# A change to a kernel

A Trainium2 kernel in raw Bass. Each change is traced through the code before it is run; then its result is given, and at the end why.

## The inputs

From the reference program:

~~~python
kernel_name = 'mk_macaron_d1_jaxref_r8_bf0d4b'
_drawn_inputs = setup_inputs
def setup_inputs(seed: int=0):
    np.random.seed(seed)
    _w = jnp.asarray
    def _L0_attn_setup():
        import jax, jax.numpy as jnp
        import numpy as np
        DIM = 128
        HEADS = 16
        HEAD_DIM = 64
        WINDOW = 64
        key = jax.random.key(seed)
        ks = jax.random.split(key, 9)
        s = lambda fan_in: 1.0 / np.sqrt(fan_in)
        x = jax.random.normal(ks[0], (2, 256, DIM), dtype=jnp.float32)
        W1 = jax.random.uniform(ks[1], (DIM, DIM), jnp.float32, -s(DIM), s(DIM))
        b1 = jax.random.uniform(ks[2], (DIM,), jnp.float32, -s(DIM), s(DIM))
        W2 = jax.random.uniform(ks[3], (DIM, DIM), jnp.float32, -s(DIM), s(DIM))
        b2 = jax.random.uniform(ks[4], (DIM,), jnp.float32, -s(DIM), s(DIM))
        Wg = jax.random.uniform(ks[5], (3 * HEADS * HEAD_DIM, DIM), jnp.float32, -s(DIM), s(DIM))
        bg = jax.random.uniform(ks[6], (3 * HEADS * HEAD_DIM,), jnp.float32, -s(DIM), s(DIM))
        Wo = jax.random.uniform(ks[7], (DIM, HEADS * HEAD_DIM), jnp.float32, -s(HEADS * HEAD_DIM), s(HEADS * HEAD_DIM))
        bo = jax.random.uniform(ks[8], (DIM,), jnp.float32, -s(HEADS * HEAD_DIM), s(HEADS * HEAD_DIM))
        return {'x': x, 'W1': W1, 'b1': b1, 'W2': W2, 'b2': b2, 'Wg': Wg, 'bg': bg, 'Wo': Wo, 'bo': bo}
    _L0_attn_in = _L0_attn_setup()
    def _L0_ffn_setup():
        import jax, jax.numpy as jnp
        import numpy as np
        DIM = 128
        HIDDEN = 384
        SCALE = 1.0 / 127.0
        def _dequant(w_int, dtype):
            return w_int.astype(dtype) * jnp.asarray(SCALE, dtype)
        key = jax.random.key(seed)
        k_x, k_g, k_u, k_d = jax.random.split(key, 4)
        x = jax.random.normal(k_x, (4, 256, DIM), dtype=jnp.float32)
        w_gate = jax.random.randint(k_g, (HIDDEN, DIM), -127, 128, dtype=jnp.int32)
        w_up = jax.random.randint(k_u, (HIDDEN, DIM), -127, 128, dtype=jnp.int32)
        w_down = jax.random.randint(k_d, (DIM, HIDDEN), -127, 128, dtype=jnp.int32)
        return {'x': x, 'w_gate': w_gate, 'w_up': w_up, 'w_down': w_down}
    _L0_ffn_in = _L0_ffn_setup()
    _d = {'L0_attn_x': _L0_attn_in['x'], 'L0_attn_W1': _L0_attn_in['W1'], 'L0_attn_b1': _L0_attn_in['b1'], 'L0_attn_W2': _L0_attn_in['W2'], 'L0_attn_b2': _L0_attn_in['b2'], 'L0_attn_Wg': _L0_attn_in['Wg'], 'L0_attn_bg': _L0_attn_in['bg'], 'L0_attn_Wo': _L0_attn_in['Wo'], 'L0_attn_bo': _L0_attn_in['bo'], 'L0_ffn_w_gate': _L0_ffn_in['w_gate'], 'L0_ffn_w_up': _L0_ffn_in['w_up'], 'L0_ffn_w_down': _L0_ffn_in['w_down']}
    _x0 = _d['L0_attn_x']
    _d['L0_attn_x'] = jax.random.normal(jax.random.fold_in(jax.random.key(seed), 1), (4, 1024, 128), dtype=_x0.dtype)
    del _x0
    return _d
def setup_inputs(seed=0):
    import zlib
    import numpy as np
    out = dict(_drawn_inputs(seed))
    spreads = {}
    factors = {'L0_attn_W1': 8.0,
     'L0_attn_b1': 8.0,
     'L0_attn_W2': 8.0,
     'L0_attn_b2': 8.0,
     'L0_attn_Wg': 8.0,
     'L0_attn_bg': 8.0,
     'L0_attn_Wo': 8.0,
     'L0_attn_bo': 8.0}
    for name, (base, spread) in spreads.items():
        noise = np.random.default_rng([zlib.crc32(name.encode()), seed]).standard_normal(out[name].shape)
        drawn = base * np.exp(spread * noise) if base else spread * noise
        out[name] = jnp.asarray(drawn.astype(out[name].dtype))
    for name, factor in factors.items():
        out[name] = (out[name] * factor).astype(out[name].dtype)
    return out
~~~

## The kernel

This version passes the check below. Parts that the changes do not touch are left out, as marked.

~~~python
from contextlib import ExitStack
import concourse.bass as bass
from concourse import mybir
F32 = mybir.dt.float32
F32R = mybir.dt.float32r
BF16 = mybir.dt.bfloat16
I32 = mybir.dt.int32
ALU = mybir.AluOpType
ACT = mybir.ActivationFunctionType
AX = mybir.AxisListType
P = 128
BANK = 512
MASKED = -3.0e38
EPS = 1e-5
class Tally:
    def __init__(self, sem, events, step=1):
        self.sem, self.events, self.step = sem, list(events), step
        self.per_pass = len(self.events) * step
    def after(self, event, turn):
        return (turn + 1) * self.per_pass + (self.events.index(event) + 1) * self.step
    def before(self, event, turn):
        return turn * self.per_pass + (self.events.index(event) + 1) * self.step
def macaron(nc, x, w1t, b1, w2t, b2, wqkvt, bqk, bv, wot, bo, wgatet, wupt, wdownt, out):
    TOK, D = x.shape
    BATCH, N = 4, TOK // 4
    DH, WINDOW = 64, 64
    PAIRS = wot.shape[0] // P
    TURNS = BATCH * PAIRS
    HID = wgatet.shape[1]
    HB = HID // P
    FS = 1.0 / 127.0
    CH = 512
    CHUNKS = TOK // CH
    CT = CH // P
    assert D == P and N == 1024 and CH == BANK
    STEPS = N // P
# ... lines 37 to 42 left out
    T_LAG, PV_LAG = 3, 5
    HEADS = "AB"
    SCORE = (0, 2)
    TRANSPOSED = (4, 5)
    ATTEND = 6
    MISC = 7
    ATTEND_AT = {5: 0, 7: 1, 1: 2, 3: 3}
    OUTPUTS = {6: "o0", 0: "o1", 2: "o2", 4: "o3"}
    JOBS = {1: "v0", 2: "k0", 3: "v1", 4: "k1", 5: "q0", 6: "q1"}
    FIRST = {"k0": 4, "k1": 5, "q0": 6, "q1": 3}
    JOB_ORDER = list(JOBS.values())
    T_BANK = {"ln1": 1, "ln2": 7}
    DOWN = 0
    WORK = 7
    hidden_keys = [(q * P + WINDOW, w) for q, w in zip(at_step, width)]
    EARLY = [lo >= BANK for lo, _ in hidden_keys]
    with ExitStack() as ctx:
        def sb(name, shape, dt=F32):
            return ctx.enter_context(nc.sbuf_tensor(name, shape, dt))
        def sem(name):
            return ctx.enter_context(nc.semaphore(name))
# ... lines 64 to 71 left out
        bo_row = sb("bo_row", [1, P])
        ones_row = sb("ones_row", [1, P])
        bo_all = sb("bo_all", [P, P])
        wo_sb = sb("wo_sb", [P, PAIRS, P])
# ... lines 76 to 78 left out
        h_sb = sb("h_sb", [P, TOK])
        probs = [sb(f"probs{c}", [P, 2, width[c]]) for c in range(STEPS)]
# ... lines 81 to 84 left out
        recips = sb("recips", [P, STEPS, 2])
        qt = [[sb(f"qt{r}{s}", [P, N], F32R) for s in range(2)] for r in range(2)]
        kt = [[sb(f"kt{r}{s}", [P, N], F32R) for s in range(2)] for r in range(2)]
        wq_sb = sb("wq_sb", [P, PAIRS * P])
        vs = [sb(f"vs{r}", [P, STEPS, P]) for r in range(2)]
        ends = {c: sb(f"ends{c}", [P, 2 * DH]) for c in range(STEPS) if shared[c]}
        vh = sb("vh", [P, STEPS - 1, P])
        attn = sb("attn", [P, STEPS // 2, 2 * P])
        hslot = [sb(f"hslot{r}", [P, N]) for r in range(2)]
        wslot = [sb(f"wslot{r}", [P, 3, P]) for r in range(2)]
        bslot = [sb(f"bslot{r}", [P, 2]) for r in range(2)]
        LNS = ["ln1", "ln2"]
        xn = {"ln1": [sb(f"xn_ln1{k}", [P, CT, D]) for k in range(2)], "ln2": [sb("xn_ln2", [P, CT, D])]}
# ... lines 98 to 100 left out
        veps = {ln: sb(f"veps_{ln}", [P, CT]) for ln in LNS}
        mhalf = sb("mhalf", [P, CT])
        xth = [sb(f"xth{k}", [P, 2, CH], F32R) for k in range(2)]
        gated = sb("gated", [P, HB, CH])
        hidden = [probst[k][:].rearrange("p t q -> p (t q)")[:, 0:HB * CH].rearrange("p (j n) -> p j n", j=HB) for k in range(2)]
        x2t = sb("x2t", [P, CH])
        y1 = sb("y1", [P, CH])
        iload = probs[1][:].rearrange("p h n -> p (h n)").bitcast(I32)
        bvx = vs[0]
        banks = ctx.enter_context(nc.psum_tensor("banks", [P, 8, BANK], F32))
        ints_loaded = sem("ints_loaded")
        x_loaded = [sem(f"x_loaded{k}") for k in range(3)]
        loaded = sem("loaded")
# ... lines 114 to 117 left out
        bq_scaled = sem("bq_scaled")
        bvx_ready = sem("bvx_ready")
        bo_done = sem("bo_done")
        stored = sem("stored")
        idle = sem("idle")
        table = sem("table")
        class Phase:
            pass
        def phase(name, lns):
            t = Phase()
            T = lambda n, ev, step=1: Tally(sem(f"{name}_{n}"), ev, step)
            t.stat = {ln: T(f"stat_{ln}", [f"{s}{k}" for s in "sa" for k in range(CT)]) for ln in lns}
            t.rstd = {ln: T(f"rstd_{ln}", ["e", "r"]) for ln in lns}
            t.norm = {ln: T(f"norm_{ln}", [f"n{k}" for k in range(CT)] if ln == "ln1" else ["n3"]) for ln in lns}
            t.tr = {ln: T(f"tr_{ln}", ["t"]) for ln in lns}
            t.copied = {ln: T(f"copied_{ln}", ["c"]) for ln in lns}
            t.xlo = T("xlo", ["l"])
            t.gu = T("gu", [f"g{j}" for j in range(HB)] + [f"u{j}" for j in range(HB)])
            t.silu = T("silu", [f"g{j}" for j in range(HB)])
            t.hid = T("hid", [f"h{j}" for j in range(HB)])
            t.down = T("down", ["d"])
            t.x1 = T("x1", ["x"])
            t.biased = T("biased", ["b"])
            t.m1 = T("m1", ["m"])
            t.y1 = T("y1", ["y"])
            t.m2 = T("m2", ["m"])
            t.h = T("h", ["h"])
            return t
        pa, pd = phase("a", LNS), phase("d", LNS[:1])
        T = lambda n, ev, step=1: Tally(sem(n), ev, step)
        by_head = [f"{c}{h}" for c in range(STEPS) for h in HEADS]
# ... lines 149 to 156 left out
        def taker(c, g):
            return int(g == 2) if c % 2 else g % 2
# ... lines 159 to 161 left out
        proj_qk = T("proj_qk", ["k0", "k1", "q0", "q1"])
# ... lines 163 to 166 left out
        wo_done = T("wo_done", ["o0", "o1", "o2", "o3"])
        wo_added = T("wo_added", ["o0", "o1", "o2", "o3"])
        halves = T("halves", HEADS, 16)
        slots = T("slots", ["h", "w", "q", "b"], 16)
        credits = {
            "sync": [slots, halves],
            "vector": [masked, maxed, inverted, taken[1], v_done, wo_added, qk_done],
            "scalar": [exped, taken[0], attn_out, qk_high],
            "tensor": [scored, turned, attended, proj_qk, proj_v, wo_done],
            "gpsimd": [normed],
        }
        for t in (pa, pd):
            credits["vector"] += [*t.stat.values(), t.xlo, t.hid, t.x1]
            credits["gpsimd"] += [*t.rstd.values(), t.norm["ln1"], t.biased]
            credits["tensor"] += [*t.tr.values(), t.gu, t.down, t.m1, t.m2]
            credits["scalar"] += [*t.copied.values(), t.silu, t.y1, t.h]
        credits["vector"] += [pa.norm["ln2"]]
        def done(eng, tally, event, t):
            if t >= 0:
                eng.wait_ge(tally.sem, tally.after(event, t))
        def chunk(t):
            return slice(t * CH, (t + 1) * CH)
        def give_credits(eng, name):
            for t in credits[name]:
                eng.sem_inc(t.sem, t.per_pass)
        def half(h):
            return slice(DH * h, DH * h + DH)
        def back(i, c, lag):
            return (i, c - lag) if c >= lag else (i - 1, c - lag + STEPS)
        def two_back(i, c):
            p = c // 2
            return (p - 2, i) if p >= 2 else (p + 2, i - 1)
        def last_pair(i, p):
            return (p - 1, i) if p else (STEPS // 2 - 1, i - 1)
        def job_turn(job, i):
            return i + 1 if job[0] in "kq" else i - 1 if job in ("o1", "o2", "o3") else i
        def runs(job, carry, more):
            return more if job[0] in "kq" else carry or job not in ("o1", "o2", "o3")
        block = ctx.enter_context(nc.Block())
        @block.sync
        def _(sp):
# ... lines 208 to 210 left out
            x_parts = [slice(0, CT), slice(CT, 2 * CT), slice(2 * CT, TOK // P)]
            sp.dma_start(resident[:, x_parts[0], :], x_src[:, x_parts[0], :]).then_inc(x_loaded[0], 16)
            for dst, src in ((iload[:, 0:HID], wgatet), (iload[:, HID:2 * HID], wupt),
                             (iload[:, 2 * HID:3 * HID].rearrange("p (j n) -> p j n", j=HB), wdownt.rearrange("(j p) n -> p j n", p=P))):
                sp.dma_start(dst, src).then_inc(ints_loaded, 16)
            for k in (1, 2):
                sp.dma_start(resident[:, x_parts[k], :], x_src[:, x_parts[k], :]).then_inc(x_loaded[k], 16)
            for dst, src in (
                (w1_sb[:], w1t), (w2_sb[:], w2t), (b1_sb[:], b1), (b2_sb[:], b2),
                (bqk_sb[:], bqk.rearrange("p (g t) -> p g t", t=2)), (bv_sb[:], bv),
                (wo_sb[:], wot.rearrange("(g p) n -> p g n", p=P)), (bo_row[:], bo), (wq_sb[:], wqkvt[:, 0:PAIRS * P]),
            ):
                sp.dma_start(dst, src).then_inc(loaded, 16)
            w_src = wqkvt.rearrange("p (t g n) -> p t g n", t=3, n=P)
            def load_slots(n, r):
                h_at = sp.snap((n // PAIRS) * N) if not isinstance(n, int) else 0
                g_at = sp.snap(n % PAIRS) if not isinstance(n, int) else n
                if not isinstance(n, int):
                    sp.wait_ge(proj_v.sem, proj_v.after("v1", n - 2))
                    sp.wait_ge(qk_done.sem, qk_done.after("q1", n - 2))
                if not (isinstance(n, int) and n == 0):
                    sp.wait_ge(slots.sem, slots.after("b", n - 1))
                sp.dma_start(hslot[r][:], h_sb[:, bass.ds(h_at, N)]).then_inc(slots.sem, 16)
                sp.dma_start(wslot[r][:, 1:3, :].unsqueeze(2), w_src[:, 1:3, bass.ds(g_at, 1), :]).then_inc(slots.sem, 16)
                sp.dma_start(wslot[r][:, 0:1, :], wq_sb[:].rearrange("p (g n) -> p g n", n=P)[:, bass.ds(g_at, 1), :]).then_inc(slots.sem, 16)
                sp.dma_start(bslot[r][:].unsqueeze(1), bqk_sb[:, bass.ds(g_at, 1), :]).then_inc(slots.sem, 16)
            sp.wait_ge(bq_scaled, 2)
            sp.wait_ge(pa.h.sem, pa.h.after("h", N // CH - 1))
            load_slots(0, 0)
            load_slots(1, 1)
            def value_halves(n, r):
                sp.wait_ge(v_done.sem, v_done.after("v1", n))
                sp.wait_ge(attended.sem, attended.after(STEPS // 2 - 1, n - 1))
                for h in range(2):
                    sp.dma_start(vh[half(h), :, half(h)], vs[r][0:DH, 1:STEPS, half(h)]).then_inc(halves.sem, 16)
            sp.wait_ge(zeroed, 1)
            sp.wait_ge(pa.h.sem, pa.h.after("h", CHUNKS - 1))
            with sp.Fori(0, TURNS // 2 - 1) as i:
                for r in range(2):
                    value_halves(i * 2 + r, r)
                    load_slots(i * 2 + 2 + r, r)
            for r in range(2):
                value_halves(TURNS - 2 + r, r)
            out_dst = out.rearrange("(k p) d -> p k d", p=P)
            with sp.Fori(0, CHUNKS) as t:
                at = sp.snap(t * CT)
                sp.wait_ge(pd.x1.sem, pd.x1.after("x", t))
                sp.dma_start(out_dst[:, bass.ds(at, CT), :], resident[:, bass.ds(at, CT), :]).then_inc(stored, 16)
            sp.wait_ge(stored, 16 * CHUNKS)
        @block.gpsimd
        def _(pool):
# ... lines 262 to 271 left out
            def rstd_of(ph, ln, t):
                done(pool, ph.stat[ln], f"a{CT - 1}", t)
                done(pool, ph.norm[ln], "n3", t - 3)
                pool.sem_inc(idle, 1)
                nc.gpsimd.tensor_scalar(veps[ln][:], mv[ln][t % 3][:, :, 1], EPS, None, ALU.add).then_inc(ph.rstd[ln].sem, 1)
                done(pool, ph.rstd[ln], "e", t)
                nc.gpsimd.tensor_tensor(rstd[ln][t % 3][:], veps[ln][:], mhalf[:], ALU.pow).then_inc(ph.rstd[ln].sem, 1)
            def layernorm(ph, t):
                done(pool, ph.rstd["ln1"], "r", t)
                done(pool, ph.tr["ln1"], "t", t - 2)
                pool.sem_inc(idle, 1)
                for k in range(CT):
                    nc.gpsimd.tensor_scalar(xn["ln1"][t % 2][:, k, :], xres[:, t * CH + k * D:t * CH + (k + 1) * D], mv["ln1"][t % 3][:, k, 0:1],
                                            rstd["ln1"][t % 3][:, k:k + 1], ALU.subtract, ALU.mult).then_inc(ph.norm["ln1"].sem, 1)
            def add_bias(t):
                if t == 0:
                    pool.wait_ge(bo_done, 2)
                done(pool, pa.norm["ln2"], "n3", t)
                here = xres[:, chunk(t)].rearrange("p (k d) -> p k d", d=D)
                nc.gpsimd.tensor_tensor(here, here, bo_all[:].unsqueeze(1).to_broadcast([P, CT, P]), ALU.add).then_inc(pa.biased.sem, 1)
            def feed_forward(ph):
                for t in range(3):
                    rstd_of(ph, "ln1", t)
                    if t < 2:
                        layernorm(ph, t)
                if ph is pa:
                    nc.gpsimd.memset(vh[:], 0.0).then_inc(zeroed, 1)
                for t in range(CHUNKS + 2):
                    if ph is pa and 0 <= t - 2 < CHUNKS:
                        rstd_of(pa, "ln2", t - 2)
                    if t + 2 < CHUNKS:
                        layernorm(ph, t + 2)
                    if ph is pa and 0 <= t - 2 < CHUNKS:
                        add_bias(t - 2)
                    if t + 3 < CHUNKS:
                        rstd_of(ph, "ln1", t + 3)
            feed_forward(pa)
            def normalise(c, i):
                pool.wait_ge(inverted.sem, inverted.after(c, i))
                pool.sem_inc(idle, 1)
                for h in range(2):
                    here = probs[c][:, h, 0:fulls[c] * P]
                    last = nc.gpsimd.tensor_scalar(here, here, recips[:, c, h:h + 1], None, ALU.mult)
                    if shared[c]:
                        last = nc.gpsimd.tensor_scalar(ends[c][:, half(h)], probs[c][:, h, fulls[c] * P:width[c]], recips[:, c, h:h + 1], None, ALU.mult)
                    last.then_inc(normed.sem, 1)
# ... lines 318 to 322 left out
        def _(act):
            give_credits(act, "scalar")
            def queries_keys(name, n, r, bank=MISC):
                kind, j = name[0], int(name[1])
                act.wait_ge(proj_qk.sem, proj_qk.after(name, n))
                nc.scalar.activation((qt if kind == "q" else kt)[r][0][:, j * BANK:(j + 1) * BANK], banks[:, bank, :], ACT.Identity,
                                     bias=bslot[r][:, 0:1] if kind == "q" else bslot[r][:, 1:2]).then_inc(qk_high.sem, 1)
            def copy_transposed(ph, ln, t):
                done(act, ph.tr[ln], "t", t)
                if ln == "ln1":
                    done(act, ph.gu, f"u{HB - 1}", t - 2)
                    nc.scalar.activation(xth[t % 2][:, 0, :], banks[:, T_BANK[ln], :], ACT.Copy).then_inc(ph.copied[ln].sem, 1)
                else:
                    done(act, ph.m1, "m", t - 1)
                    nc.scalar.activation(x2t[:], banks[:, T_BANK[ln], :], ACT.Copy).then_inc(ph.copied[ln].sem, 1)
            def silus(ph, t):
                for j in range(HB):
                    done(act, ph.gu, f"g{j}", t)
                    done(act, ph.hid, f"h{j}", t - 1)
                    nc.scalar.activation(gated[:, j, :], banks[:, 1 + j, :], ACT.Silu, scale=FS).then_inc(ph.silu.sem, 1)
            def inner(t):
                done(act, pa.m1, "m", t)
                done(act, pa.m2, "m", t - 1)
                nc.scalar.activation(y1[:], banks[:, T_BANK["ln2"], :], ACT.Silu, bias=b1_sb[:]).then_inc(pa.y1.sem, 1)
            def hidden_state(t):
                done(act, pa.m2, "m", t)
                nc.scalar.activation(h_sb[:, chunk(t)], banks[:, T_BANK["ln2"], :], ACT.Identity, bias=b2_sb[:]).then_inc(pa.h.sem, 1)
            def feed_forward(ph):
                if ph is pa:
                    copy_transposed(ph, "ln1", 0)
                for t in range(CHUNKS + 3):
                    if t < CHUNKS:
                        silus(ph, t)
                    if ph is pa and t == 0:
                        act.wait_ge(bo_done, 1)
                        nc.scalar.activation(bo_all[:], banks[:, WORK, 0:P], ACT.Copy).then_inc(bo_done, 1)
                    if ph is pa and 0 <= t - 3 < CHUNKS:
                        hidden_state(t - 3)
                    if t + 1 < CHUNKS:
                        copy_transposed(ph, "ln1", t + 1)
                    if ph is pa and 0 <= t - 2 < CHUNKS:
                        if t - 2 == CHUNKS - 1:
                            queries_keys("q0", 0, 0, FIRST["q0"])
                        copy_transposed(pa, "ln2", t - 2)
                        if t - 2 == CHUNKS - 2:
                            queries_keys("k0", 0, 0, FIRST["k0"])
                        if t - 2 == CHUNKS - 1:
                            queries_keys("q1", 0, 0, FIRST["q1"])
                        inner(t - 2)
                        if t - 2 == CHUNKS - 2:
                            queries_keys("k1", 0, 0, FIRST["k1"])
                        if t - 2 == CHUNKS - 1:
                            act.wait_ge(pa.y1.sem, pa.y1.after("y", t - 2))
                            nc.scalar.activation(spare[:], b1_sb[:], ACT.Exp, scale=0.0).then_inc(table, 1)
            feed_forward(pa)
            def exps(c, i):
                act.wait_ge(turned.sem, turned.after((c, groups[c] - 1), i - 1))
                for h in range(2):
                    act.wait_ge(maxed.sem, maxed.after(f"{c}{HEADS[h]}", i))
                    src = banks[:, SCORE[h]:SCORE[h] + 2, :].rearrange("p b n -> p (b n)")[:, 0:width[c]]
                    nc.scalar.activation(probs[c][:, h, :], src, ACT.Exp, bias=negmax[:, c, h:h + 1],
                                         accum_out=sums[:, c, h:h + 1]).then_inc(exped.sem, 1)
            def take(c, g, i):
                act.wait_ge(turned.sem, turned.after((c, g), i))
                act.wait_ge(attended.sem, attended.after(*two_back(i, c)))
                w = min(4, turns_in[c] - 4 * g)
                nc.scalar.activation(probst[c // 2 % 2][:, 4 * g:4 * g + w, c % 2 * P:(c % 2 + 1) * P],
                                     banks[:, TRANSPOSED[g % 2], 0:w * P].rearrange("p (t q) -> p t q", q=P), ACT.Copy).then_inc(taken[0].sem, 1)
            def attention_out(p, i):
                act.wait_ge(attended.sem, attended.after(p, i))
                act.wait_ge(wo_done.sem, wo_done.after(f"o{p}", i - 1))
                nc.scalar.activation(attn[:, p, :], banks[:, ATTEND, 0:2 * P], ACT.Copy).then_inc(attn_out.sem, 1)
            def step(c, i, r, carry=True, more=True):
                ti, tc = back(i, c, T_LAG)
                turning = carry or c >= T_LAG
                mine = [g for g in range(groups[tc]) if turning and taker(tc, g) == 0]
                for g in mine:
                    if g < 2:
                        take(tc, g, ti)
                exps(c, i)
                if c in ATTEND_AT and (carry or c >= PV_LAG):
                    for g in mine:
                        if g >= 2:
                            take(tc, g, ti)
                    attention_out(ATTEND_AT[c], i if c >= PV_LAG else i - 1)
                job = JOBS.get(c, "none")
                if job[0] in "kq" and runs(job, carry, more):
                    queries_keys(job, job_turn(job, i), 1 - r if job_turn(job, 0) else r)
                if c not in ATTEND_AT or not (carry or c >= PV_LAG):
                    for g in mine:
                        if g >= 2:
                            take(tc, g, ti)
            for c in range(STEPS):
                step(c, 0, 0, carry=False)
            with act.Fori(0, TURNS // 2 - 1) as i2:
                for c in range(STEPS):
                    step(c, i2 * 2 + 1, 1)
# ... lines 420 to 434 left out
        def _(dve):
# ... lines 436 to 439 left out
            def statistics(ph, ln, t):
                done(dve, ph.norm[ln], "n3", t - 3)
                if ln == "ln2":
                    done(dve, ph.x1, "x", t)
                for k in range(CT):
                    nc.vector.bn_stats(stats[ln][t % 2][:, k, :], xres[:, t * CH + k * D:t * CH + (k + 1) * D]).then_inc(ph.stat[ln].sem, 1)
                done(dve, ph.stat[ln], f"s{CT - 1}", t)
                for k in range(CT):
                    nc.vector.bn_aggr(mv[ln][t % 3][:, k, :], stats[ln][t % 2][:, k, :]).then_inc(ph.stat[ln].sem, 1)
            def layernorm2(t):
                done(dve, pa.tr["ln2"], "t", t - 1)
                done(dve, pa.rstd["ln2"], "r", t)
                for k in range(CT):
                    last = nc.vector.tensor_scalar(xn["ln2"][0][:, k, :], xres[:, t * CH + k * D:t * CH + (k + 1) * D], mv["ln2"][t % 3][:, k, 0:1],
                                                   rstd["ln2"][t % 3][:, k:k + 1], ALU.subtract, ALU.mult)
                last.then_inc(pa.norm["ln2"].sem, 1)
            def low(ph, t):
                done(dve, ph.copied["ln1"], "c", t)
                done(dve, ph.gu, f"u{HB - 1}", t - 2)
                nc.vector.tensor_tensor(xth[t % 2][:, 1, :], banks[:, T_BANK["ln1"], :], xth[t % 2][:, 0, :], ALU.subtract).then_inc(ph.xlo.sem, 1)
            def gate(ph, t):
                for j in range(HB):
                    done(dve, ph.silu, f"g{j}", t)
                    done(dve, ph.gu, f"u{j}", t)
                    done(dve, ph.down, "d", t - 2)
                    nc.vector.tensor_tensor(hidden[t % 2][:, j, :], gated[:, j, :], banks[:, 1 + HB + j, :], ALU.mult).then_inc(ph.hid.sem, 1)
            def residual(ph, t):
                done(dve, ph.down, "d", t)
                here = xres[:, chunk(t)]
                nc.vector.scalar_tensor_tensor(out=here, in0=banks[:, DOWN, :], scalar=0.5 * FS * FS, in1=here,
                                               op0=ALU.mult, op1=ALU.add).then_inc(ph.x1.sem, 1)
            def queries_keys_low(name, n, r, bank=MISC):
                kind, j = name[0], int(name[1])
                dve.wait_ge(qk_high.sem, qk_high.after(name, n))
                high, low = (t[:, j * BANK:(j + 1) * BANK] for t in (qt if kind == "q" else kt)[r])
                nc.vector.scalar_tensor_tensor(out=low, in0=banks[:, bank, :], scalar=bslot[r][:, 0:1] if kind == "q" else bslot[r][:, 1:2],
                                               in1=high, op0=ALU.add, op1=ALU.subtract).then_inc(qk_done.sem, 1)
            def feed_forward(ph):
                if ph is pa:
                    for t in range(3):
                        dve.wait_ge(x_loaded[t], 16)
                        statistics(ph, "ln1", t)
                        if t == 0:
                            dve.wait_ge(ints_loaded, 16 * 3)
                            nc.vector.tensor_copy(wff[:], iload[:, 0:2 * HID].rearrange("p (j n) -> p j n", n=P)).then_inc(weights_ready, 1)
                            nc.vector.tensor_copy(wdn[:], iload[:, 2 * HID:3 * HID].rearrange("p (j n) -> p j n", n=P)).then_inc(weights_ready, 1)
                if ph is pa:
                    low(ph, 0)
                    dve.wait_ge(loaded, 16 * 9)
                    for g in range(PAIRS):
                        nc.vector.tensor_scalar(bvx[:, g, :], bvx[:, g, :], bv_sb[:, g:g + 1], None, ALU.mult).then_inc(bvx_ready, 1)
                    nc.vector.tensor_scalar(bqk_sb[:, :, 0], bqk_sb[:, :, 0], DH ** -0.5, None, ALU.mult).then_inc(bq_scaled, 1)
                    nc.vector.tensor_scalar(wq_sb[:], wq_sb[:], DH ** -0.5, None, ALU.mult).then_inc(bq_scaled, 1)
                for t in range(CHUNKS + 2):
                    if t < CHUNKS:
                        gate(ph, t)
                    if ph is pa and 0 <= t - 2 < CHUNKS:
                        layernorm2(t - 2)
                    if t + 1 < CHUNKS:
                        low(ph, t + 1)
                    if t + 3 < CHUNKS:
                        statistics(ph, "ln1", t + 3)
                    if 0 <= t - 1 < CHUNKS:
                        residual(ph, t - 1)
                        if ph is pa:
                            statistics(pa, "ln2", t - 1)
                        if ph is pa and t == CHUNKS:
                            queries_keys_low("k0", 0, 0, FIRST["k0"])
                            queries_keys_low("k1", 0, 0, FIRST["k1"])
            feed_forward(pa)
            def row_max(c, i):
# ... lines 511 to 513 left out
                for heads in ([slice(0, 2)] if lo < BANK < hi else [slice(0, 1), slice(1, 2)]):
                    here = rows[:, heads, lo:hi]
                    hidden = mask[:, 0:hi - lo].unsqueeze(1).to_broadcast([P, here.shape[1], hi - lo])
                    last = nc.vector.tensor_tensor(here, here, hidden, ALU.add)
                last.then_inc(masked.sem, 1)
                dve.wait_ge(masked.sem, masked.after(c, i))
                for h in range(2):
                    dve.wait_ge(scored.sem, scored.after(f"{c}{HEADS[h]}", i))
                    nc.vector.tensor_reduce(negmax[:, c, h:h + 1], rows[:, h, 0:hi], AX.X, ALU.max, negate=True).then_inc(maxed.sem, 1)
            def invert(c, i):
                dve.wait_ge(exped.sem, exped.after(f"{c}B", i))
                nc.vector.reciprocal(recips[:, c, :], sums[:, c, :]).then_inc(inverted.sem, 1)
            def take(c, g, i):
                dve.wait_ge(turned.sem, turned.after((c, g), i))
                dve.wait_ge(attended.sem, attended.after(*two_back(i, c)))
                w = min(4, turns_in[c] - 4 * g)
                nc.vector.tensor_copy(probst[c // 2 % 2][:, 4 * g:4 * g + w, c % 2 * P:(c % 2 + 1) * P],
                                      banks[:, TRANSPOSED[g % 2], 0:w * P].rearrange("p (t q) -> p t q", q=P)).then_inc(taken[1].sem, 1)
            def values(name, n, r):
                j = int(name[1])
                dve.wait_ge(proj_v.sem, proj_v.after(name, n))
                nc.vector.tensor_copy(vs[r][:, 4 * j:4 * j + 4, :].rearrange("p m d -> p (m d)"), banks[:, MISC, :]).then_inc(v_done.sem, 1)
# ... lines 536 to 544 left out
            def evict(job, i, r, carry, more):
# ... lines 546 to 553 left out
                else:
                    queries_keys_low(job, job_turn(job, i), 1 - r if job_turn(job, 0) else r)
            def step(c, i, r, carry=True, more=True):
                ti, tc = back(i, c, T_LAG)
                turning = carry or c >= T_LAG
                row_max(c, i)
                for g in range(groups[tc]):
                    if turning and taker(tc, g) == 1:
                        take(tc, g, ti)
                job = JOBS.get(c, "none")
                if job[0] == "v":
                    evict(job, i, r, carry, more)
                invert(c, i)
                if c in OUTPUTS:
                    evict(OUTPUTS[c], i, r, carry, more)
                if job[0] in "kq":
                    evict(job, i, r, carry, more)
            queries_keys_low("q0", 0, 0, FIRST["q0"])
            queries_keys_low("q1", 0, 0, FIRST["q1"])
            for c in range(STEPS):
                step(c, 0, 0, carry=False)
            with dve.Fori(0, TURNS // 2 - 1) as i2:
                for c in range(STEPS):
                    step(c, i2 * 2 + 1, 1)
# ... lines 578 to 595 left out
        def _(pe):
# ... lines 597 to 610 left out
            def gate_up(ph, t):
                done(pe, ph.xlo, "l", t)
                for j in range(2 * HB):
                    if j < HB:
                        done(pe, ph.silu, f"g{j}", t - 1)
                    else:
                        done(pe, ph.hid, f"h{j - HB}", t - 1)
                    if ph is pd and t == 0 and 1 + j == ATTEND:
                        pe.wait_ge(wo_added.sem, wo_added.after("o3", TURNS - 1))
                    mm(banks[:, 1 + j, :], wff[:, j, :], xth[t % 2][:, 0, :], start=True, stop=False)
                    mm(banks[:, 1 + j, :], wff[:, j, :], xth[t % 2][:, 1, :], start=False, stop=True).then_inc(ph.gu.sem, 1)
            def down(ph, t):
                done(pe, ph.hid, f"h{HB - 1}", t)
                done(pe, ph.x1, "x", t - 1)
                for k in range(CT):
# ... lines 626 to 628 left out
                    if k == 1 and ph is pa and 0 <= t - 1 < CHUNKS:
                        transposed(pa, "ln2", t - 1)
                last.then_inc(ph.down.sem, 1)
            def inner(t):
                done(pe, pa.copied["ln2"], "c", t)
                mm(banks[:, T_BANK["ln2"], :], w1_sb[:], x2t[:], start=True, stop=True).then_inc(pa.m1.sem, 1)
            def outer(t):
                done(pe, pa.y1, "y", t)
                mm(banks[:, T_BANK["ln2"], :], w2_sb[:], y1[:], start=True, stop=True).then_inc(pa.m2.sem, 1)
            def project(name, n, r, bank=MISC):
                kind, j = name[0], int(name[1])
                if name == "k0":
                    pe.wait_ge(slots.sem, slots.after("b", n))
                w = wslot[r][:, "qkv".index(kind), :]
                bank = banks[:, bank, :]
                if kind != "v":
                    last = mm(bank, w, hslot[r][:, j * BANK:(j + 1) * BANK], start=True, stop=True)
                else:
                    for m in range(4):
                        toks = slice((4 * j + m) * P, (4 * j + m + 1) * P)
                        last = mm(bank[:, m * P:(m + 1) * P], hslot[r][:, toks], w, start=True, stop=True)
                last.then_inc((proj_v if kind == "v" else proj_qk).sem, 1)
            def feed_forward(ph):
                if ph is pa:
                    transposed(ph, "ln1", 0)
                    pe.wait_ge(weights_ready, 2)
                for t in range(CHUNKS + 3):
                    if t < CHUNKS:
                        gate_up(ph, t)
                    if ph is pa and t == 0:
                        pe.wait_ge(loaded, 16 * 9)
                        pe.wait_ge(consts, 2)
                        pe.wait_ge(bvx_ready, PAIRS)
                        for g in range(PAIRS):
                            mm(banks[:, WORK, 0:P], bvx[:, g, :], wo_sb[:, g, :], start=(g == 0), stop=False)
                        mm(banks[:, WORK, 0:P], ones_row[:], bo_row[:], start=False, stop=True).then_inc(bo_done, 1)
                    if ph is pa and t == 2:
                        pe.wait_ge(bo_done, 2)
                    if ph is pa and 0 <= t - 3 < CHUNKS:
                        outer(t - 3)
                    if t + 1 < CHUNKS:
                        transposed(ph, "ln1", t + 1)
                    if 0 <= t - 1 < CHUNKS:
                        down(ph, t - 1)
                        if ph is pa and t == CHUNKS:
                            project("k0", 0, 0, FIRST["k0"])
                    elif ph is pa and 0 <= t - 2 < CHUNKS:
                        project("q0", 0, 0, FIRST["q0"])
                        transposed(pa, "ln2", t - 2)
                        project("q1", 0, 0, FIRST["q1"])
                    if ph is pa and 0 <= t - 2 < CHUNKS:
                        inner(t - 2)
                    if ph is pa and t == CHUNKS:
                        project("k1", 0, 0, FIRST["k1"])
            pe.wait_ge(gp_const, 5)
            feed_forward(pa)
            def misc_read(job, n):
                if job[0] in "kq":
                    pe.wait_ge(qk_done.sem, qk_done.after(job, n))
                else:
                    pe.wait_ge(v_done.sem, v_done.after(job, n))
# ... lines 690 to 755 left out
            def turns_of(c, i, gs):
                for g in gs:
                    if g < groups[c]:
                        turn(c, g, i)
            def step(c, i, r, carry=True, more=True):
                ti, tc = back(i, c, T_LAG)
                turning = carry or c >= T_LAG
                attending = c in ATTEND_AT and (carry or c >= PV_LAG)
                score(c, i, r)
                if turning:
                    turns_of(tc, ti, (0, 1))
                job = JOBS.get(c, "none")
                if c in JOBS and runs(job, carry, more):
                    k = JOB_ORDER.index(job)
                    earlier = [name for name in JOB_ORDER[:k] if runs(name, carry, more)]
                    name, t = (earlier[-1], i) if earlier else (JOB_ORDER[-1], i - 1)
                    misc_read(name, job_turn(name, t))
                    if not carry and k == 0:
                        done(pe, pa.h, "h", CHUNKS - 1)
                    project(job, job_turn(job, i), 1 - r if job_turn(job, 0) else r)
                if turning and attending:
                    turns_of(tc, ti, (2, 3))
                if attending:
                    attend(ATTEND_AT[c], *((i, r) if c >= PV_LAG else (i - 1, 1 - r)))
                if c in OUTPUTS and runs(OUTPUTS[c], carry, more):
                    output(OUTPUTS[c], job_turn(OUTPUTS[c], i))
                if turning and not attending:
                    turns_of(tc, ti, (2, 3))
# ... lines 784 to 804 left out
def kernel(L0_attn_x, L0_attn_W1, L0_attn_b1, L0_attn_W2, L0_attn_b2, L0_attn_Wg, L0_attn_bg, L0_attn_Wo, L0_attn_bo,
# ... lines 806 to 822 left out
    for name, a in arrays.items():
        feed[f"in_{name}"] = np.ascontiguousarray(a)
        args.append(nc.dram_tensor(f"in_{name}", a.shape, mybir.dt.from_np(a.dtype), kind="ExternalInput").ap())
    out = nc.dram_tensor("y", arrays["x"].shape, F32, kind="ExternalOutput").ap()
# ... lines 827 to 830 left out
~~~

## The check

Each version is built for the chip and then run in the instruction-level simulator with its race detector on. The run must end, and the outputs must be finite and agree with the reference within bounds. A version can fail by a data race, a semaphore race, a deadlock, NaN or inf, wrong values, a read of memory that it has not written, or a refusal by the build. The simulator fills memory that was never written with NaN and refuses most reads of bytes that still belong to an earlier tile.

## Change 1, to the kernel above

~~~diff
--- before.py
+++ after.py
@@ -85,13 +85,14 @@
         recips = sb("recips", [P, STEPS, 2])
         qt = [[sb(f"qt{r}{s}", [P, N], F32R) for s in range(2)] for r in range(2)]
         kt = [[sb(f"kt{r}{s}", [P, N], F32R) for s in range(2)] for r in range(2)]
-        wq_sb = sb("wq_sb", [P, PAIRS * P])
+        wq_sb = probs[3][:].rearrange("p h n -> p (h n)")[:, 0:PAIRS * P]
+        wsplit = sb("wsplit", [P, 2, 2, P], F32R)
         vs = [sb(f"vs{r}", [P, STEPS, P]) for r in range(2)]
         ends = {c: sb(f"ends{c}", [P, 2 * DH]) for c in range(STEPS) if shared[c]}
         vh = sb("vh", [P, STEPS - 1, P])
         attn = sb("attn", [P, STEPS // 2, 2 * P])
         hslot = [sb(f"hslot{r}", [P, N]) for r in range(2)]
-        wslot = [sb(f"wslot{r}", [P, 3, P]) for r in range(2)]
+        wslot = [sb("wslot0", [P, 3, P]), sb("wslot1", [P, 1, P])]
         bslot = [sb(f"bslot{r}", [P, 2]) for r in range(2)]
         LNS = ["ln1", "ln2"]
         xn = {"ln1": [sb(f"xn_ln1{k}", [P, CT, D]) for k in range(2)], "ln2": [sb("xn_ln2", [P, CT, D])]}
@@ -101,6 +102,12 @@
         veps = {ln: sb(f"veps_{ln}", [P, CT]) for ln in LNS}
         mhalf = sb("mhalf", [P, CT])
         xth = [sb(f"xth{k}", [P, 2, CH], F32R) for k in range(2)]
+        hsplit = [xth[k][:].rearrange("p a n -> p (a n)") for k in range(2)]
+        wk_raw = vs[1][:].rearrange("p k d -> p (k d)")
+        w_parts = (kt[1], kt[0])
+        h_parts = qt[1]
+        h_dram = nc.dram_tensor("h_split", [P, 2, TOK], F32R, kind="Internal").ap()
+        w_dram = nc.dram_tensor("w_split", [P, 2, 2, PAIRS * P], F32R, kind="Internal").ap()
         gated = sb("gated", [P, HB, CH])
         hidden = [probst[k][:].rearrange("p t q -> p (t q)")[:, 0:HB * CH].rearrange("p (j n) -> p j n", j=HB) for k in range(2)]
         x2t = sb("x2t", [P, CH])
@@ -121,6 +128,11 @@
         stored = sem("stored")
         idle = sem("idle")
         table = sem("table")
+        w_high = sem("w_high")
+        w_low = sem("w_low")
+        w_stored = sem("w_stored")
+        h_stored = sem("h_stored")
+        first_slot = sem("first_slot")
         class Phase:
             pass
         def phase(name, lns):
@@ -142,6 +154,8 @@
             t.y1 = T("y1", ["y"])
             t.m2 = T("m2", ["m"])
             t.h = T("h", ["h"])
+            t.h_high = T("h_high", ["h"])
+            t.h_low = T("h_low", ["h"])
             return t
         pa, pd = phase("a", LNS), phase("d", LNS[:1])
         T = lambda n, ev, step=1: Tally(sem(n), ev, step)
@@ -167,19 +181,20 @@
         wo_done = T("wo_done", ["o0", "o1", "o2", "o3"])
         wo_added = T("wo_added", ["o0", "o1", "o2", "o3"])
         halves = T("halves", HEADS, 16)
-        slots = T("slots", ["h", "w", "q", "b"], 16)
+        slots = T("slots", ["h", "w", "b"], 16)
+        parts = T("parts", ["h0", "h1", "w"], 16)
         credits = {
-            "sync": [slots, halves],
+            "sync": [slots, parts, halves],
             "vector": [masked, maxed, inverted, taken[1], v_done, wo_added, qk_done],
             "scalar": [exped, taken[0], attn_out, qk_high],
             "tensor": [scored, turned, attended, proj_qk, proj_v, wo_done],
             "gpsimd": [normed],
         }
         for t in (pa, pd):
-            credits["vector"] += [*t.stat.values(), t.xlo, t.hid, t.x1]
+            credits["vector"] += [*t.stat.values(), t.xlo, t.hid, t.x1, t.h_low]
             credits["gpsimd"] += [*t.rstd.values(), t.norm["ln1"], t.biased]
             credits["tensor"] += [*t.tr.values(), t.gu, t.down, t.m1, t.m2]
-            credits["scalar"] += [*t.copied.values(), t.silu, t.y1, t.h]
+            credits["scalar"] += [*t.copied.values(), t.silu, t.y1, t.h, t.h_high]
         credits["vector"] += [pa.norm["ln2"]]
         def done(eng, tally, event, t):
             if t >= 0:
@@ -218,7 +233,7 @@
             for dst, src in (
                 (w1_sb[:], w1t), (w2_sb[:], w2t), (b1_sb[:], b1), (b2_sb[:], b2),
                 (bqk_sb[:], bqk.rearrange("p (g t) -> p g t", t=2)), (bv_sb[:], bv),
-                (wo_sb[:], wot.rearrange("(g p) n -> p g n", p=P)), (bo_row[:], bo), (wq_sb[:], wqkvt[:, 0:PAIRS * P]),
+                (wo_sb[:], wot.rearrange("(g p) n -> p g n", p=P)), (bo_row[:], bo), (wq_sb, wqkvt[:, 0:PAIRS * P]), (wk_raw, wqkvt[:, PAIRS * P:2 * PAIRS * P]),
             ):
                 sp.dma_start(dst, src).then_inc(loaded, 16)
             w_src = wqkvt.rearrange("p (t g n) -> p t g n", t=3, n=P)
@@ -231,13 +246,42 @@
                 if not (isinstance(n, int) and n == 0):
                     sp.wait_ge(slots.sem, slots.after("b", n - 1))
                 sp.dma_start(hslot[r][:], h_sb[:, bass.ds(h_at, N)]).then_inc(slots.sem, 16)
-                sp.dma_start(wslot[r][:, 1:3, :].unsqueeze(2), w_src[:, 1:3, bass.ds(g_at, 1), :]).then_inc(slots.sem, 16)
-                sp.dma_start(wslot[r][:, 0:1, :], wq_sb[:].rearrange("p (g n) -> p g n", n=P)[:, bass.ds(g_at, 1), :]).then_inc(slots.sem, 16)
+                sp.dma_start(wslot[r][:, 2 - 2 * r, :].unsqueeze(1), w_src[:, 2, bass.ds(g_at, 1), :]).then_inc(slots.sem, 16)
                 sp.dma_start(bslot[r][:].unsqueeze(1), bqk_sb[:, bass.ds(g_at, 1), :]).then_inc(slots.sem, 16)
+            def store_rows(t):
+                sp.wait_ge(pa.h_low.sem, pa.h_low.after("h", t))
+                for k in range(2):
+                    sp.dma_start(h_dram[:, k, chunk(t)], h_parts[k][:, t % 2 * CH:(t % 2 + 1) * CH]).then_inc(h_stored, 16)
+            def load_parts(n):
+                h_at = sp.snap((n // PAIRS) * N) if not isinstance(n, int) else 0
+                g_at = sp.snap((n % PAIRS) * P) if not isinstance(n, int) else n * P
+                if not isinstance(n, int):
+                    sp.wait_ge(proj_qk.sem, proj_qk.after("q1", n - 1))
+                    sp.wait_ge(parts.sem, parts.after("w", n - 1))
+                for k in range(2):
+                    sp.dma_start(hsplit[k], h_dram[:, k, bass.ds(h_at, N)]).then_inc(parts.sem, 16)
+                sp.dma_start(wsplit[:], w_dram[:, :, :, bass.ds(g_at, P)]).then_inc(parts.sem, 16)
             sp.wait_ge(bq_scaled, 2)
+            for j, src in enumerate((wq_sb, wk_raw)):
+                sp.dma_start(wslot[0][:, j, :], src[:, 0:P]).then_inc(first_slot, 16)
+            for j in range(2):
+                sp.wait_ge(w_low, j + 1)
+                for k in range(2):
+                    sp.dma_start(w_dram[:, j, k, :], w_parts[j][k][:]).then_inc(w_stored, 16)
+            store_rows(0)
+            store_rows(1)
             sp.wait_ge(pa.h.sem, pa.h.after("h", N // CH - 1))
             load_slots(0, 0)
             load_slots(1, 1)
+            for t in range(2, CHUNKS - 2):
+                store_rows(t)
+            sp.wait_ge(pa.gu.sem, pa.gu.after(f"u{HB - 1}", CHUNKS - 1))
+            sp.wait_ge(w_stored, 16 * 4)
+            sp.wait_ge(h_stored, 16 * 2 * (CHUNKS - 2))
+            load_parts(1)
+            for t in range(CHUNKS - 2, CHUNKS):
+                store_rows(t)
+            sp.wait_ge(h_stored, 16 * 2 * CHUNKS)
             def value_halves(n, r):
                 sp.wait_ge(v_done.sem, v_done.after("v1", n))
                 sp.wait_ge(attended.sem, attended.after(STEPS // 2 - 1, n - 1))
@@ -249,6 +293,7 @@
                 for r in range(2):
                     value_halves(i * 2 + r, r)
                     load_slots(i * 2 + 2 + r, r)
+                    load_parts(i * 2 + 2 + r)
             for r in range(2):
                 value_halves(TURNS - 2 + r, r)
             out_dst = out.rearrange("(k p) d -> p k d", p=P)
@@ -347,6 +392,15 @@
             def hidden_state(t):
                 done(act, pa.m2, "m", t)
                 nc.scalar.activation(h_sb[:, chunk(t)], banks[:, T_BANK["ln2"], :], ACT.Identity, bias=b2_sb[:]).then_inc(pa.h.sem, 1)
+                act.wait_ge(pa.h.sem, pa.h.after("h", t))
+                if t >= 2:
+                    act.wait_ge(h_stored, 16 * 2 * (t - 1))
+                nc.scalar.activation(h_parts[0][:, t % 2 * CH:(t % 2 + 1) * CH], h_sb[:, chunk(t)], ACT.Copy).then_inc(pa.h_high.sem, 1)
+            def weight_parts():
+                act.wait_ge(bq_scaled, 2)
+                act.wait_ge(loaded, 16 * 10)
+                for j, src in enumerate((wq_sb, wk_raw)):
+                    nc.scalar.activation(w_parts[j][0][:], src, ACT.Copy).then_inc(w_high, 1)
             def feed_forward(ph):
                 if ph is pa:
                     copy_transposed(ph, "ln1", 0)
@@ -356,6 +410,8 @@
                     if ph is pa and t == 0:
                         act.wait_ge(bo_done, 1)
                         nc.scalar.activation(bo_all[:], banks[:, WORK, 0:P], ACT.Copy).then_inc(bo_done, 1)
+                    if ph is pa and t == 1:
+                        weight_parts()
                     if ph is pa and 0 <= t - 3 < CHUNKS:
                         hidden_state(t - 3)
                     if t + 1 < CHUNKS:
@@ -365,6 +421,7 @@
                             queries_keys("q0", 0, 0, FIRST["q0"])
                         copy_transposed(pa, "ln2", t - 2)
                         if t - 2 == CHUNKS - 2:
+                            act.wait_ge(w_stored, 16 * 4)
                             queries_keys("k0", 0, 0, FIRST["k0"])
                         if t - 2 == CHUNKS - 1:
                             queries_keys("q1", 0, 0, FIRST["q1"])
@@ -413,6 +470,8 @@
                         if g >= 2:
                             take(tc, g, ti)
             for c in range(STEPS):
+                if c == 1:
+                    act.wait_ge(h_stored, 16 * 2 * CHUNKS)
                 step(c, 0, 0, carry=False)
             with act.Fori(0, TURNS // 2 - 1) as i2:
                 for c in range(STEPS):
@@ -468,6 +527,16 @@
                 here = xres[:, chunk(t)]
                 nc.vector.scalar_tensor_tensor(out=here, in0=banks[:, DOWN, :], scalar=0.5 * FS * FS, in1=here,
                                                op0=ALU.mult, op1=ALU.add).then_inc(ph.x1.sem, 1)
+            def weight_rests():
+                for j, src in enumerate((wq_sb, wk_raw)):
+                    dve.wait_ge(w_high, j + 1)
+                    nc.vector.tensor_tensor(w_parts[j][1][:], src, w_parts[j][0][:], ALU.subtract).then_inc(w_low, 1)
+            def row_rests(t):
+                done(dve, pa.h_high, "h", t)
+                if t >= 2:
+                    dve.wait_ge(h_stored, 16 * 2 * (t - 1))
+                cols = slice(t % 2 * CH, (t % 2 + 1) * CH)
+                nc.vector.tensor_tensor(h_parts[1][:, cols], h_sb[:, chunk(t)], h_parts[0][:, cols], ALU.subtract).then_inc(pa.h_low.sem, 1)
             def queries_keys_low(name, n, r, bank=MISC):
                 kind, j = name[0], int(name[1])
                 dve.wait_ge(qk_high.sem, qk_high.after(name, n))
@@ -485,11 +554,11 @@
                             nc.vector.tensor_copy(wdn[:], iload[:, 2 * HID:3 * HID].rearrange("p (j n) -> p j n", n=P)).then_inc(weights_ready, 1)
                 if ph is pa:
                     low(ph, 0)
-                    dve.wait_ge(loaded, 16 * 9)
+                    dve.wait_ge(loaded, 16 * 10)
                     for g in range(PAIRS):
                         nc.vector.tensor_scalar(bvx[:, g, :], bvx[:, g, :], bv_sb[:, g:g + 1], None, ALU.mult).then_inc(bvx_ready, 1)
                     nc.vector.tensor_scalar(bqk_sb[:, :, 0], bqk_sb[:, :, 0], DH ** -0.5, None, ALU.mult).then_inc(bq_scaled, 1)
-                    nc.vector.tensor_scalar(wq_sb[:], wq_sb[:], DH ** -0.5, None, ALU.mult).then_inc(bq_scaled, 1)
+                    nc.vector.tensor_scalar(wq_sb, wq_sb, DH ** -0.5, None, ALU.mult).then_inc(bq_scaled, 1)
                 for t in range(CHUNKS + 2):
                     if t < CHUNKS:
                         gate(ph, t)
@@ -503,6 +572,10 @@
                         residual(ph, t - 1)
                         if ph is pa:
                             statistics(pa, "ln2", t - 1)
+                        if ph is pa and t == 2:
+                            weight_rests()
+                        if ph is pa and 3 <= t <= CHUNKS:
+                            row_rests(t - 3)
                         if ph is pa and t == CHUNKS:
                             queries_keys_low("k0", 0, 0, FIRST["k0"])
                             queries_keys_low("k1", 0, 0, FIRST["k1"])
@@ -571,6 +644,9 @@
             queries_keys_low("q0", 0, 0, FIRST["q0"])
             queries_keys_low("q1", 0, 0, FIRST["q1"])
             for c in range(STEPS):
+                if c == 1:
+                    for t in range(CHUNKS - 2, CHUNKS):
+                        row_rests(t)
                 step(c, 0, 0, carry=False)
             with dve.Fori(0, TURNS // 2 - 1) as i2:
                 for c in range(STEPS):
@@ -637,16 +713,25 @@
                 mm(banks[:, T_BANK["ln2"], :], w2_sb[:], y1[:], start=True, stop=True).then_inc(pa.m2.sem, 1)
             def project(name, n, r, bank=MISC):
                 kind, j = name[0], int(name[1])
+                whole = isinstance(n, int) and n == 0
                 if name == "k0":
+                    if whole:
+                        pe.wait_ge(slots.sem, slots.after("b", n))
+                        pe.wait_ge(first_slot, 16 * 2)
+                    else:
+                        pe.wait_ge(parts.sem, parts.after("w", n))
+                if name == "v0":
                     pe.wait_ge(slots.sem, slots.after("b", n))
-                w = wslot[r][:, "qkv".index(kind), :]
                 bank = banks[:, bank, :]
-                if kind != "v":
-                    last = mm(bank, w, hslot[r][:, j * BANK:(j + 1) * BANK], start=True, stop=True)
-                else:
+                if kind == "v":
                     for m in range(4):
                         toks = slice((4 * j + m) * P, (4 * j + m + 1) * P)
-                        last = mm(bank[:, m * P:(m + 1) * P], hslot[r][:, toks], w, start=True, stop=True)
+                        last = mm(bank[:, m * P:(m + 1) * P], hslot[r][:, toks], wslot[r][:, 2 - 2 * r, :], start=True, stop=True)
+                elif whole:
+                    last = mm(bank, wslot[0][:, "qk".index(kind), :], hslot[r][:, j * BANK:(j + 1) * BANK], start=True, stop=True)
+                else:
+                    for t, (sw, sh) in enumerate(((0, 0), (0, 1), (1, 0))):
+                        last = mm(bank, wsplit[:, "qk".index(kind), sw, :], hsplit[sh][:, j * BANK:(j + 1) * BANK], start=t == 0, stop=t == 2)
                 last.then_inc((proj_v if kind == "v" else proj_qk).sem, 1)
             def feed_forward(ph):
                 if ph is pa:
@@ -656,7 +741,7 @@
                     if t < CHUNKS:
                         gate_up(ph, t)
                     if ph is pa and t == 0:
-                        pe.wait_ge(loaded, 16 * 9)
+                        pe.wait_ge(loaded, 16 * 10)
                         pe.wait_ge(consts, 2)
                         pe.wait_ge(bvx_ready, PAIRS)
                         for g in range(PAIRS):
~~~

### Trace

1. The hunks in order.
- Buffers: `wq_sb` becomes a view of `probs[3]`. `wsplit` [P,2,2,P] F32R is new. `wslot[1]` shrinks to [P,1,P].
- Views: `hsplit` is laid over `xth`, `wk_raw` over `vs[1]`, `w_parts` over `kt[1]` and `kt[0]`, `h_parts` over `qt[1]`. DRAM tensors `h_dram` and `w_dram` are new.
- Semaphores: `w_high`, `w_low`, `w_stored`, `h_stored`, `first_slot`, and tallies `h_high`, `h_low`, `parts`. `slots` drops event "q". Credits follow.
- Sync: one more `loaded` DMA, then `first_slot`, the weight stores, `store_rows` and `load_parts`.
- Scalar: `hidden_state` also writes `h_parts[0]`. `weight_parts` is new, with extra waits before `k0` and before step 1.
- Vector: `weight_rests` and `row_rests` are new, and `loaded` is awaited at 160.
- Tensor: `project` takes `wslot[0]` at turn 0 and three split matmuls later.

2. Shapes. TOK=4096, CHUNKS=8, CT=4, HB=3, PAIRS=8, TURNS=32. `wk_raw` is 8*128=1024 columns, and `kt` halves have 1024. `hsplit[k]` is 2*512=1024 columns, matching `h_dram[:, k, ds(h_at, N)]`. `wslot[r][:, 2 - 2 * r, :]` gives index 2 for r=0 and 0 for r=1, both inside. `wsplit` takes `w_dram[:, :, :, ds(g_at, P)]`, [P,2,2,128], and both are F32R, so no cast DMA is issued on sync. The `probs[3]` view needs width[3] of at least 512. The line that defines `width` is left out, so nothing is concluded. Space falls: minus 4096 for `wq_sb`, plus 2048, minus 1024.

3. Does `loaded` reach 160? The list had 9 entries and gains `wk_raw`, so 10*16=160. Vector, scalar and tensor all wait for `16 * 10`, the full total.

4. Is `wq_sb` intact when read? Vector scales it and increments `bq_scaled`. `weight_parts` waits for 2, and sync waits for 2 before the `first_slot` copies. `probs[3]` is next written by exps(3, 0). Before that, scalar passed `act.wait_ge(w_stored, 16 * 4)`, which follows `w_low` 2, and `project("k0", 0, ...)` waited for `first_slot` 32, which is upstream of the scores. The view closes. `wk_raw` in `vs[1]` is first overwritten by values("v0", 1, 1), behind the same chain.

5. Are the weight parts in `kt` overwritten early? `kt[0]` is first written by queries_keys("k0", 0, 0) at t=8, directly behind the `w_stored` wait at 64. There are four stores of 16, so 64 is the whole total and no partial mix can meet it. `kt[1]` is written in turn 0 for turn 1, later still.

6. Deadlock in the prologue? Scalar runs `weight_parts` at t=1. Vector runs `weight_rests` at t=2, and sync then stores. Scalar's hidden_state(2) at t=5 needs `h_stored` 32. Vector's row_rests(0) at t=3 and row_rests(1) at t=4 come before that, and sync has both stores ahead of the h wait. hidden_state(7) needs 192, six chunks, and store_rows(5) stands before sync's `gu` wait. Chunks 6 and 7 wait for vector's row_rests at c==1. Vector's step 0 needs scalar's step 0, which precedes scalar's wait for 256. No cycle appears in the printed lines.

7. `load_parts`. For n=1, sync waits for `gu` u2 of chunk 7, the last reader of `xth` in phase a, then for `w_stored` 64 and `h_stored` 192. At that point sync has issued exactly 6 chunks, 12 DMAs, 192 in all, so this wait is on a full total. In the loop, load_parts(2) waits for `proj_qk` q1 of turn 1, done in PE turn 0 at step 6, and for `parts` "w" of turn 1. Only one group is in flight on `parts`. The last is n=31, projected during turn 30. At phase d, scalar writes `xth` only after `tr`, incremented by the PE after its last projection. These close.

8. `h_stored` as the guard of the two-slot ring `h_parts`. Writers of the count: `sp.dma_start(h_dram[:, k, chunk(t)], ...).then_inc(h_stored, 16)`, two per chunk. Readers: scalar `act.wait_ge(h_stored, 16 * 2 * (t - 1))` and the same line on vector.
- t=2: the slot is 0, last used by chunk 0, and the wait is for 32, meant as "chunk 0 stored".
- t=5: slot 1, chunk 3, wait 128.
- t=7: slot 1, chunk 5, wait 192.

9. Can other increments meet the wait of 32? store_rows(1) waits only for `pa.h_low` of chunk 1. Scalar's hidden_state(1) precedes hidden_state(2), and row_rests(1) needs nothing from chunk 2. Sync issues store_rows(0) and store_rows(1) back to back with no wait on `h_stored` between them. So up to four DMAs, 64 counts, can be in flight when scalar waits for 32.

10. Does the queue order the completions? The Trainium skill's DMA page states that completion is not FIFO per issuing engine, that each SDMA engine posts its own +1, and that two DMAs in flight on one semaphore can let a wait pass before the earlier one has landed. Eight counts from each of the four DMAs make 32 while chunk 0's source is still being read. Scalar then writes `h_parts[0][:, 0:512]` over it.

11. Does another chain close it? Scalar's `pa.h` wait is on its own output. Vector's `h_high` wait orders it behind scalar only. Sync reports nothing else about chunk 0's stores. Its next step, `wait_ge(pa.h.sem, pa.h.after("h", 1))`, is about `h_sb`, and load_slots(0) and (1) inform only sync itself and the PE through `slots`. No line stops chunk 1's increments from arriving before the wait of 32 is met. The same holds for t=4, where store_rows(3) may be in flight beside chunk 2, and on through t=6, where the wait of 160 stands beside chunk 5. At t=7 the total before store_rows(6) is 192, and store_rows(6) needs sync to have waited for 192 first, so that one closes.

12. Contrast with neighbouring counts: `slots` and `parts` are awaited in full before the next group is issued, and `x_loaded` has one semaphore per part. Only `h_stored` is awaited at intermediate totals with later DMAs unordered against the wait.

13. Tensor side: the three matmuls go start, middle, stop in one bank with F32R operands on both sides. They compute high·high, high·low and low·high, and the dropped term is tiny. Turn 0 reads `wslot[0]` entries 0 and 1, filled by `first_slot`. Values wait for `slots` "b". Nothing fails here.

14. Weighing. The one fault found is the partial wait on `h_stored`, first met at scalar's hidden_state(2). The ambiguity of the wait is in the ordering itself. The data overwrite behind it depends on timing and is its consequence. The unseen width of `probs[3]` remains unjudged. The forecast is that the race detector rejects the `h_stored` wait as one that chunk 1's increments can meet as well as chunk 0's.

Verdict before the run: it fails with a semaphore race (chance of passing: 17 in 100).

### Result

The version was refused by the build.

~~~text
ValueError: only gpsimd can initiate dmas that cast (dtypes that differ, or float32r to float32r), but attempted to cast in_=AP(tensor=SBTensorHandle(name='kt10', shape=VecI64([128, 1024]), dtype=dt.float32r, base_partition=0, manual_sbuf_range=None, manual_base_name=None, donated_from=None), offset=0, ap=[[1024, 128], [1, 1024]], const_val=None, runtime_checks=(), dep_tracking_offset=None) to out=AP(tensor=DRamTensorHandle(name='w_split', shape=VecI64([128, 2, 2, 1024]), dtype=dt.float32r, base_partition=0, manual_sbuf_range=None, manual_base_name=None, donated_from=None), offset=0, ap=[[4096, 128], [1, 1024]], const_val=None, runtime_checks=(), dep_tracking_offset=None)
  line 912, in kernel: macaron(nc, *args, out)
  line 221, in macaron: @block.sync
  line 270, in _: sp.dma_start(w_dram[:, j, k, :], w_parts[j][k][:]).then_inc(w_stored, 16)
~~~

## Why change 1 failed

Another version passed the same check. Against the failing version:

~~~diff
--- before.py
+++ after.py
@@ -106,8 +106,8 @@
         wk_raw = vs[1][:].rearrange("p k d -> p (k d)")
         w_parts = (kt[1], kt[0])
         h_parts = qt[1]
-        h_dram = nc.dram_tensor("h_split", [P, 2, TOK], F32R, kind="Internal").ap()
-        w_dram = nc.dram_tensor("w_split", [P, 2, 2, PAIRS * P], F32R, kind="Internal").ap()
+        h_dram = nc.dram_tensor("h_split", [P, 2, TOK], F32, kind="Internal").ap()
+        w_dram = nc.dram_tensor("w_split", [P, 2, 2, PAIRS * P], F32, kind="Internal").ap()
         gated = sb("gated", [P, HB, CH])
         hidden = [probst[k][:].rearrange("p t q -> p (t q)")[:, 0:HB * CH].rearrange("p (j n) -> p j n", j=HB) for k in range(2)]
         x2t = sb("x2t", [P, CH])
@@ -131,7 +131,7 @@
         w_high = sem("w_high")
         w_low = sem("w_low")
         w_stored = sem("w_stored")
-        h_stored = sem("h_stored")
+        h_stored = [sem(f"h_stored{k}") for k in range(2)]
         first_slot = sem("first_slot")
         class Phase:
             pass
@@ -251,23 +251,23 @@
             def store_rows(t):
                 sp.wait_ge(pa.h_low.sem, pa.h_low.after("h", t))
                 for k in range(2):
-                    sp.dma_start(h_dram[:, k, chunk(t)], h_parts[k][:, t % 2 * CH:(t % 2 + 1) * CH]).then_inc(h_stored, 16)
+                    sp.dma_start(h_dram[:, k, chunk(t)], h_parts[k][:, t % 2 * CH:(t % 2 + 1) * CH].bitcast(F32)).then_inc(h_stored[t % 2], 16)
             def load_parts(n):
                 h_at = sp.snap((n // PAIRS) * N) if not isinstance(n, int) else 0
                 g_at = sp.snap((n % PAIRS) * P) if not isinstance(n, int) else n * P
                 if not isinstance(n, int):
                     sp.wait_ge(proj_qk.sem, proj_qk.after("q1", n - 1))
-                    sp.wait_ge(parts.sem, parts.after("w", n - 1))
+                    sp.wait_ge(parts.sem, parts.after("w", n - 2))
                 for k in range(2):
-                    sp.dma_start(hsplit[k], h_dram[:, k, bass.ds(h_at, N)]).then_inc(parts.sem, 16)
-                sp.dma_start(wsplit[:], w_dram[:, :, :, bass.ds(g_at, P)]).then_inc(parts.sem, 16)
+                    sp.dma_start(hsplit[k].bitcast(F32), h_dram[:, k, bass.ds(h_at, N)]).then_inc(parts.sem, 16)
+                sp.dma_start(wsplit[:].bitcast(F32), w_dram[:, :, :, bass.ds(g_at, P)]).then_inc(parts.sem, 16)
             sp.wait_ge(bq_scaled, 2)
             for j, src in enumerate((wq_sb, wk_raw)):
                 sp.dma_start(wslot[0][:, j, :], src[:, 0:P]).then_inc(first_slot, 16)
             for j in range(2):
                 sp.wait_ge(w_low, j + 1)
                 for k in range(2):
-                    sp.dma_start(w_dram[:, j, k, :], w_parts[j][k][:]).then_inc(w_stored, 16)
+                    sp.dma_start(w_dram[:, j, k, :], w_parts[j][k][:].bitcast(F32)).then_inc(w_stored, 16)
             store_rows(0)
             store_rows(1)
             sp.wait_ge(pa.h.sem, pa.h.after("h", N // CH - 1))
@@ -277,11 +277,13 @@
                 store_rows(t)
             sp.wait_ge(pa.gu.sem, pa.gu.after(f"u{HB - 1}", CHUNKS - 1))
             sp.wait_ge(w_stored, 16 * 4)
-            sp.wait_ge(h_stored, 16 * 2 * (CHUNKS - 2))
+            for k in range(2):
+                sp.wait_ge(h_stored[k], 16 * (CHUNKS - 2))
             load_parts(1)
             for t in range(CHUNKS - 2, CHUNKS):
                 store_rows(t)
-            sp.wait_ge(h_stored, 16 * 2 * CHUNKS)
+            for k in range(2):
+                sp.wait_ge(h_stored[k], 16 * CHUNKS)
             def value_halves(n, r):
                 sp.wait_ge(v_done.sem, v_done.after("v1", n))
                 sp.wait_ge(attended.sem, attended.after(STEPS // 2 - 1, n - 1))
@@ -394,7 +396,7 @@
                 nc.scalar.activation(h_sb[:, chunk(t)], banks[:, T_BANK["ln2"], :], ACT.Identity, bias=b2_sb[:]).then_inc(pa.h.sem, 1)
                 act.wait_ge(pa.h.sem, pa.h.after("h", t))
                 if t >= 2:
-                    act.wait_ge(h_stored, 16 * 2 * (t - 1))
+                    act.wait_ge(h_stored[t % 2], 16 * 2 * (t // 2))
                 nc.scalar.activation(h_parts[0][:, t % 2 * CH:(t % 2 + 1) * CH], h_sb[:, chunk(t)], ACT.Copy).then_inc(pa.h_high.sem, 1)
             def weight_parts():
                 act.wait_ge(bq_scaled, 2)
@@ -471,7 +473,8 @@
                             take(tc, g, ti)
             for c in range(STEPS):
                 if c == 1:
-                    act.wait_ge(h_stored, 16 * 2 * CHUNKS)
+                    for k in range(2):
+                        act.wait_ge(h_stored[k], 16 * CHUNKS)
                 step(c, 0, 0, carry=False)
             with act.Fori(0, TURNS // 2 - 1) as i2:
                 for c in range(STEPS):
@@ -534,7 +537,7 @@
             def row_rests(t):
                 done(dve, pa.h_high, "h", t)
                 if t >= 2:
-                    dve.wait_ge(h_stored, 16 * 2 * (t - 1))
+                    dve.wait_ge(h_stored[t % 2], 16 * 2 * (t // 2))
                 cols = slice(t % 2 * CH, (t % 2 + 1) * CH)
                 nc.vector.tensor_tensor(h_parts[1][:, cols], h_sb[:, chunk(t)], h_parts[0][:, cols], ALU.subtract).then_inc(pa.h_low.sem, 1)
             def queries_keys_low(name, n, r, bank=MISC):
@@ -719,7 +722,7 @@
                         pe.wait_ge(slots.sem, slots.after("b", n))
                         pe.wait_ge(first_slot, 16 * 2)
                     else:
-                        pe.wait_ge(parts.sem, parts.after("w", n))
+                        pe.wait_ge(parts.sem, parts.after("w", n - 1))
                 if name == "v0":
                     pe.wait_ge(slots.sem, slots.after("b", n))
                 bank = banks[:, bank, :]
~~~

The message settles the cause. `sp.dma_start(w_dram[:, j, k, :], w_parts[j][k][:])` runs on the sync queue. Its source is `kt10`, declared `F32R`, and its destination is `w_split`, also declared `F32R`. The builder counts float32r to float32r as a cast and lets only gpsimd start one. The Trainium skill's DMA page agrees: a float32r source is read as float32, so a float32r destination always casts, and a cast is for GpSimd only. Equal dtypes on both sides therefore do not avoid the rule.

This is the first such DMA that the sync block traces, because `store_rows(0)` and `load_parts(1)` are called after it. The others have the same form: the store to `h_dram` and the loads into `hsplit[k]` and `wsplit[:]`.

The repair declares `h_dram` and `w_dram` as `F32` and puts `.bitcast(F32)` on every SBUF side. All four kinds of DMA then become plain float32 copies. The scalar and vector engines still write `F32R` tiles, and the matmuls still read `F32R` views of the same bytes. This cures the fault: no conversion was wanted, and none remains.

On a chip. The build refuses this version, so no program exists and nothing reaches a chip.

The trace in hindsight. Step 2 went wrong at "both F32R, so no cast DMA is issued on sync". It took matching dtypes as proof of no cast. The DMA page's float32r sentence and the `F32R` declarations of `w_dram` and `kt` show the refusal.

Steps 6, 7, 12 and 13 also miss a deadlock (not run); step 13's "Nothing fails here" passes over the very wait in `project` that is never met. `parts` has no group for turn 0, so after `load_parts(1)` the count, with the credit of 48 that `after` assumes, is 96. `project("k0", 1, ...)` waits for `parts.after("w", 1)`, which is 144, and `load_parts(2)` needs that projection and the same 144. The passing version waits on `n - 1` in `project` and `n - 2` in `load_parts`, which is 96.

Steps 8 to 11 on `h_stored` hold against the DMA page for t=2 and for t=4 to t=6, but no run shows that fault. The passing version does not have it: there is one semaphore per slot, and chunk t waits for 32 * (t // 2), a full total.

To carry over. When a change adds a DMA on the sync or scalar queue that touches a float32r tile, check the destination's dtype: float32r to float32r counts as a cast, so both sides need a float32 view. When a tally's first group belongs to turn 1, recount its `after` values from zero.
